# A change to a kernel

A Trainium2 kernel in raw Bass. Each change is traced through the code before it is run; then its result is given, and at the end why.

## The inputs

From the reference program:

~~~python
kernel_name = 'mk_vit_tower_d1_tok_img768_r4_8af5f6'
~~~

The reference program's inputs, by name, type and shape:

~~~text
x: float32 [32, 3, 96, 96]
L0_tok_proj_w: float32 [192, 768]
L0_tok_proj_b: float32 [192]
L0_attn_ww1: float32 [2304, 192]
L0_attn_ww2: float32 [192, 768]
L0_attn_bb2: float32 [192]
L0_attn_sx1: float32 []
L0_attn_zx1: float32 []
L0_attn_sw1: float32 []
L0_attn_zw1: float32 []
L0_attn_sq: float32 []
L0_attn_zq: float32 []
L0_attn_sk: float32 []
L0_attn_zk: float32 []
L0_attn_sa: float32 []
L0_attn_za: float32 []
L0_attn_sv: float32 []
L0_attn_zv: float32 []
L0_attn_sx2: float32 []
L0_attn_zx2: float32 []
L0_attn_sw2: float32 []
L0_attn_zw2: float32 []
L0_ffn_Wg: float32 [192, 4]
L0_ffn_bg: float32 [4]
L0_ffn_W1: float32 [4, 192, 768]
L0_ffn_b1: float32 [4, 768]
L0_ffn_W2: float32 [4, 768, 192]
L0_ffn_b2: float32 [4, 192]
~~~

## The kernel

This version passes the check below. Parts that the changes do not touch are left out, as marked.

~~~python
from contextlib import ExitStack
import concourse.bass as bass
from concourse import mybir
F32 = mybir.dt.float32
BF16 = mybir.dt.bfloat16
F16 = mybir.dt.float16
I16 = mybir.dt.int16
I32 = mybir.dt.int32
U32 = mybir.dt.uint32
ALU = mybir.AluOpType
ACT = mybir.ActivationFunctionType
AX = mybir.AxisListType
P = 128
ROUND = 1.5 * 2.0 ** 23
QMAX = 15.0
EPS = 1e-5
WSCALE = 64.0
YB = 4
NCONST = 3 + 4 + 3 + 4 + 12
X1, W1Q, QQ, KQ, AQ, VQ, X2, W2Q = range(8)
def vit_kernel(nc, patches_d, proj_w_d, proj_b_d, quant_d, ww1_d, ww2_d, bb2_d,
               gate_w_d, gate_b_d, w1_d, b1_d, w2_d, b2_d, out_d):
    _, TT, KE, _ = patches_d.shape
    T = TT * P
    E = proj_w_d.shape[2]
    EC = E // 2
    NTOK = 36
    IMGS = T // NTOK
    PAIRS = IMGS // 2
    HEADS, DH = 12, 64
    INNER = HEADS * DH
    HB = INNER // P
    _, NEXP, HM = b1_d.shape
    HID = HM * P
    CH = 288
    CI = CH // NTOK
    CHUNKS = T // CH
    PPC = PAIRS // CHUNKS
    HT = HEADS * NTOK
    TRI = 3
    TR = TRI * NTOK
    TRIS = HEADS // TRI
    G3 = HEADS // (2 * TRI)
    SG = 2 * TRIS
    SLOT_TILES = (T + NEXP * (P - 1)) // P
    SLOTS = SLOT_TILES * P
    ROW = 2 * E + 4
    QG, VG = HB // 2, PPC
    with ExitStack() as ctx:
        def sb(name, shape, dt=F32):
            return ctx.enter_context(nc.sbuf_tensor(name, shape, dt))
        def sem(name):
            return ctx.enter_context(nc.semaphore(name))
        def psum(name, shape):
            return ctx.enter_context(nc.psum_tensor(name, shape, F32))
        lin_bank = [psum(f"lin_bank{i}", [P, 2, 512]) for i in range(2)]
        score_bank = psum("score_bank", [P, 512])
        probT_bank = psum("probT_bank", [P, 512])
        head_bank = psum("head_bank", [P, 2, 512])
        emb_bank = [head_bank[:, 0], head_bank[:, 1], lin_bank[1][:, 0], lin_bank[1][:, 1]]
        up_bank = [lin_bank[i // 2][:, i % 2] for i in range(4)]
        slotT_bank = [score_bank[:], probT_bank[:]]
        down_bank = [head_bank[:, 0], head_bank[:, 1]]
        patches = sb("patches", [P, TT, KE, P])
        proj_w = sb("proj_w", [P, KE, E])
        proj_b = sb("proj_b", [P, E])
        bb2 = sb("bb2", [P, E])
        quant = sb("quant", [P, 16])
        early = sb("early", [P, 6 * INNER])
        ww1 = early[0:EC].rearrange("p (c n) -> p c n", c=2)
        ww1q = sb("ww1q", [EC, 2, 3 * INNER], BF16)
        ww2 = sb("ww2", [P, HB, E])
        ww2q = sb("ww2q", [P, HB, E], BF16)
        inv = sb("inv", [P, 8])
        zr = sb("zr", [P, 8])
        lo = sb("lo", [P, 8])
        hi = sb("hi", [P, 8])
        fac = sb("fac", [P, 8])
        sxw, rq, rk, rv, cexp, ro, so, tmp = (fac[:, i:i + 1] for i in range(8))
        ident = sb("ident", [P, P])
        identb = sb("identb", [P, P], BF16)
        identh = sb("identh", [P, P], F16)
        before = sb("before", [P, P], BF16)
        ones = sb("ones", [P, P], BF16)
        row = sb("row", [P, TT, ROW])
        row16 = row[:].rearrange("p t n -> p (t n)").bitcast(F16).rearrange("p (t n) -> p t n", t=TT)
        blank = sb("blank", [P, ROW])
# ... lines 88 to 101 left out
        VB = 2 * PPC - 1
# ... lines 103 to 113 left out
        oT = sb("oT", [P, HB, T], BF16)
        xn = sb("xn", [P, 2, E])
        xnT = sb("xnT", [EC, 2, 2, P])
        gate_w = sb("gate_w", [EC, 2, NEXP])
        gate_b = sb("gate_b", [P, NEXP])
        prio = sb("prio", [P, NEXP])
        earlier = sb("earlier", [P, NEXP, NEXP])
        tile_no = sb("tile_no", [P, SLOT_TILES])
        logit = sb("logit", [P, TT, NEXP])
# ... lines 123 to 154 left out
        slots_d = nc.dram_tensor("slots", (SLOTS, ROW), F32).ap()
# ... lines 156 to 168 left out
        hb_ok, xqT_ps, xqT_ok = map(sem, ("hb_ok", "xqT_ps", "xqT_ok"))
        lin_ps, lin_int, q_ok, k_ok, v_ok = map(sem, ("lin_ps", "lin_int", "q_ok", "k_ok", "v_ok"))
        s_ps, mx_ok, dif_ok, ex_ok, den_ok, dens_ok, rden_ok, aint_ok, aq_ok = map(sem, (
            "s_ps", "mx_ok", "dif_ok", "ex_ok", "den_ok", "dens_ok", "rden_ok", "aint_ok", "aq_ok"))
        aT_ps, aT_ok, o_ps, o_int, o_ok = map(sem, ("aT_ps", "aT_ok", "o_ps", "o_int", "o_ok"))
        pr_ps, h2_ok, xn_ok, xhi_ok, xlo_ok, xnT_ps, xnT_ok, gate_ps = map(sem, (
            "pr_ps", "h2_ok", "xn_ok", "xhi_ok", "xlo_ok", "xnT_ps", "xnT_ok", "gate_ps"))
        whi_ok, wlo_ok, route, onehot_ok, count_ps, slot_ok, expert_ok = map(sem, (
            "whi_ok", "wlo_ok", "route", "onehot_ok", "count_ps", "slot_ok", "expert_ok"))
        slotT_ps, slotT_ok, up_ps, g_ok, ghi_ok, glo_ok, down_ps, res_ok, y_ok = map(sem, (
            "slotT_ps", "slotT_ok", "up_ps", "g_ok", "ghi_ok", "glo_ok", "down_ps", "res_ok", "y_ok"))
        STEPS = PAIRS + 7
        def lin_groups(i):
            if i == -1:
                return [("q", 0, n) for n in range(QG)] + [("k", 0, n) for n in range(QG)]
            out = []
            c, r = divmod(i, PPC)
            if i < 2:
                out += [("v", 0, n) for n in range(i * VG // 2, (i + 1) * VG // 2)]
            if c + 1 < CHUNKS:
                if r == 0:
                    out += [("q", c + 1, n) for n in range(QG)]
                if r == 1:
                    out += [("k", c + 1, n) for n in range(QG)]
                if r >= 2:
                    out += [("v", c + 1, n) for n in range((r - 2) * VG // 2, (r - 1) * VG // 2)]
            return out
        def tiles_at(i, delay):
            n = i - delay - 4
            if n < 0 or n % 2 or n // 2 >= PAIRS // 2:
                return []
            n //= 2
            done = [4 * NTOK * x // P for x in (n, n + 1)]
            return list(range(*done))
        lin_no, lin_order = {}, []
        ring = []
        for i in range(-1, STEPS):
            for x in lin_groups(i):
                lin_no[x] = len(lin_order)
                lin_order.append(x)
                ring.append(("lin", lin_no[x]))
            ring += [("proj", t) for t in tiles_at(i, 0)]
            ring += [("xnT", t) for t in tiles_at(i, 3)]
        ring_no = {x: n for n, x in enumerate(ring)}
        SPLITS = [(1, e, c) for e in range(NEXP) for c in range(2)] + [(2, e, c) for e in range(NEXP) for c in range(2)]
        def split_views(n):
            which, e, c = SPLITS[n]
            if which == 1:
                return w1f[:, e, c], w1[:, e, 0, c], w1[:, e, 1, c]
            ms = slice(c * HM // 2, (c + 1) * HM // 2)
            return w2f[:, e, ms], w2[:, e, 0, ms], w2[:, e, 1, ms]
        WCH = [(s, c) for s in range(3) for c in range(2)] + [(3, c) for c in range(2)]
        def weight_views(n):
            s, c = WCH[n]
            if s < 3:
                cols = slice(s * INNER, (s + 1) * INNER)
                return W1Q, ww1[:, c, cols], wint[0:EC, n % 2], ww1q[:, c, cols]
            ms = slice(c * HB // 2, (c + 1) * HB // 2)
            return W2Q, ww2[:, ms], wint[:, n % 2, 0:HB // 2 * E].rearrange("p (m n) -> p m n", n=E), ww2q[:, ms]
        def groups(x):
            return x.rearrange("p (h n) -> p h n", n=NTOK)
        block = ctx.enter_context(nc.Block())
        @block.sync
        def _(sp):
# ... lines 233 to 241 left out
            sp.dma_start(ww2[:], ww2_d).then_inc(ww2_in, 16)
            sp.dma_start(gate_w[:], gate_w_d).then_inc(gate_in, 16)
            sp.dma_start(gate_b[:], gate_b_d.partition_broadcast(P)).then_inc(gate_in, 16)
            sp.wait_ge(emb_ps, TT)
# ... lines 246 to 259 left out
        def _(pool):
            gp = nc.gpsimd
            steps = [0]
            def step(ins):
                steps[0] += 1
                ins.then_inc(pool_step, 1)
                pool.wait_ge(pool_step, steps[0])
# ... lines 267 to 282 left out
            for t in range(TT):
                pool.wait_ge(norm_ok, t + 1)
                gp.tensor_tensor(row[:, t, 0:E], row[:, t, 0:E], bb2[:], ALU.add).then_inc(hb_ok, 1)
            step(gp.memset(blank[:, 0:2 * E], 0.0))
            gp.iota(blank[:, 2 * E:ROW].bitcast(I32), pattern=[[0, 4]], base=T, channel_multiplier=1).then_inc(blank_ok, 1)
# ... lines 288 to 304 left out
            pool.wait_ge(blank_out, 16 * SLOT_TILES)
            pool.wait_ge(xlo_ok, TT)
            pool.wait_ge(xhi_ok, TT)
            pool.wait_ge(slot_ok, 1)
            for t in range(TT):
# ... lines 310 to 321 left out
        def _(act):
            a = nc.scalar
            def weights(n):
                s, w, wi, _ = weight_views(n)
                if n >= 2:
                    act.wait_ge(w_quant, n - 1)
                a.activation(wi, w, ACT.Copy, scale=inv[0:w.shape[0], s:s + 1]).then_inc(w_int, 1)
            def tokens_T(c):
                act.wait_ge(xqT_ps, c + 1)
                off = c * CH % P
                src = score_bank[0:EC, :].bitcast(BF16)[:, 0:2 * 3 * P].rearrange("p (c n) -> p c n", c=2)
                a.copy(xqT[:, :, c * CI:(c + 1) * CI, 0:NTOK],
                       src[:, :, off:off + CH].rearrange("p c (i n) -> p c i n", n=NTOK)).then_inc(xqT_ok, 1)
            def linear(x):
                kind, c, n = x
                j = lin_no[x]
                bank = lin_bank[ring_no[("lin", j)] % 2]
                act.wait_ge(lin_ps, j + 1)
                if kind == "v":
                    p = c * PPC + n
                    if p == 0:
                        act.wait_ge(w_quant, len(WCH))
                    if p >= 2:
                        act.wait_ge(v_ok, p - 1)
                    a.activation(vint[:, p % 2].rearrange("p (s n) -> p s n", s=2), bank[:, :, 0:INNER // 2],
                                 ACT.Copy, scale=rv).then_inc(lin_int, 1)
                    return
                m = 2 * n
                if kind == "k":
                    m += HB
                if c >= 1 and n == 0:
                    act.wait_ge(q_ok if kind == "q" else k_ok, 4 * c if kind == "q" else c)
                a.activation(qkint[:, m:m + 2], bank[:, :, 0:CH], ACT.Copy,
                             scale=rq if kind == "q" else rk).then_inc(lin_int, 1)
            act.wait_ge(scales_ok, 1)
            act.wait_ge(ww1_in, 16)
# ... lines 358 to 368 left out
            for i in range(STEPS):
                if 1 <= i <= len(SPLITS):
# ... lines 371 to 376 left out
                    a.activation(whi, w, ACT.Copy, scale=WSCALE).then_inc(whi_ok, 1)
                if i < PAIRS:
                    b = i % 2
                    act.wait_ge(dif_ok, i + 1)
# ... lines 381 to 383 left out
                p = i - 2
                if 0 <= p < PAIRS:
                    act.wait_ge(o_ps, p + 1)
                    if p >= 4 and p % 2 == 0:
                        act.wait_ge(o_ok, p // 2 - 1)
                    dst = oint[:, p // 2 % 2, :, (p % 2) * 2 * NTOK:(p % 2 + 1) * 2 * NTOK]
                    a.activation(dst.rearrange("p m (r n) -> p r m n", r=2),
                                 head_bank[:, :, 0:HB * NTOK].rearrange("p r (m n) -> p r m n", m=HB),
                                 ACT.Copy, scale=ro).then_inc(o_int, 1)
                for x in lin_groups(i):
                    linear(x)
                for t in tiles_at(i, 2):
                    act.wait_ge(xn_ok, t + 1)
                    a.copy(row16[:, t, 2 * E:3 * E], xn[:, t % 2]).then_inc(xhi_ok, 1)
                p = i - 1
                if 0 <= p < PAIRS:
                    act.wait_ge(aT_ps, p + 1)
                    if p >= 2:
                        act.wait_ge(o_ps, p - 1)
                    a.copy(aT[:, p % 2], probT_bank[:, 0:HT // 2].bitcast(BF16)).then_inc(aT_ok, 1)
                for t in tiles_at(i, 3):
                    act.wait_ge(xnT_ps, t + 1)
                    if t >= 2:
                        act.wait_ge(gate_ps, t - 1)
                    a.copy(xnT[:, t % 2], lin_bank[ring_no[("xnT", t)] % 2][0:EC, 0, 0:2 * P].rearrange(
                        "p (c n) -> p c n", c=2)).then_inc(xnT_ok, 1)
            act.wait_ge(const_ok, 1)
            a.activation(warm[:], nhalf[0:1], ACT.Gelu)
            act.wait_ge(b12_in, 32)
            act.wait_ge(expert_ok, 1)
            for j in range(SLOT_TILES):
                e = act.value_load(expert[0:1, j:j + 1], min_val=0, max_val=NEXP - 1)
                for m in range(HM):
                    n = j * HM + m
# ... lines 418 to 423 left out
        def _(dve):
            d = nc.vector
            steps = [0]
            def step(ins):
                steps[0] += 1
                ins.then_inc(setup, 1)
                dve.wait_ge(setup, steps[0])
            def mul(out, x, y):
                step(d.tensor_tensor(out, x, y, ALU.mult))
            d.memset(score_bank[:], 0.0).then_inc(psum_clear, 1)
            d.memset(probT_bank[:], 0.0).then_inc(psum_clear, 1)
            dve.wait_ge(quant_in, 16)
            scl, zero = quant[:, 0:8], quant[:, 8:16]
# ... lines 437 to 447 left out
            mul(ro, tmp, inv[:, X2:X2 + 1])
            d.tensor_tensor(so, scl[:, X2:X2 + 1], scl[:, W2Q:W2Q + 1], ALU.mult).then_inc(scales_ok, 1)
            dve.wait_ge(scales_ok, 1)
            def clip(out, x, s, n=P, base=0):
                return d.tensor_scalar(out, x, lo[base:base + n, s:s + 1], hi[base:base + n, s:s + 1],
                                       ALU.max, ALU.min)
            def weights(n):
                s, w, wi, wq = weight_views(n)
                dve.wait_ge(w_int, n + 1)
                clip(wq, wi, s, w.shape[0]).then_inc(w_quant, 1)
            def moments(t, n):
                d.bn_stats(stats[:, n % 2], row[:, t, 0:E]).then_inc(stat_ok, 1)
            def variance(t, n):
                dve.wait_ge(stat_ok, n + 1)
                d.bn_aggr(mv[:, t], stats[:, n % 2]).then_inc(aggr_ok, 1)
            def guard(t, n):
                dve.wait_ge(aggr_ok, n + 1)
                d.tensor_scalar(veps[:, t:t + 1], mv[:, t, 1:2], EPS, None, ALU.add).then_inc(var_ok, 1)
            def quant_tokens(t):
                dve.wait_ge(rstd_ok, t + 1)
                d.tensor_tensor(rscale[:, t:t + 1], rstd[:, t:t + 1], inv[:, X1:X1 + 1], ALU.mult).then_inc(rscale_ok, 1)
                dve.wait_ge(rscale_ok, t + 1)
                d.tensor_scalar(xint[:, t % 2], row[:, t, 0:E], mv[:, t, 0:1], rscale[:, t:t + 1],
                                ALU.subtract, ALU.mult).then_inc(norm_ok, 1)
                dve.wait_ge(norm_ok, t + 1)
                clip(xq[:, t], xint[:, t % 2], X1).then_inc(xq_ok, 1)
            def linear(x):
                kind, c, n = x
                dve.wait_ge(lin_int, lin_no[x] + 1)
                if kind == "q":
                    if c >= 2:
                        dve.wait_ge(s_ps, (c - 1) * PPC)
                    if c == 0:
                        dve.wait_ge(qpad_ok, 1)
                    for g in range(G3):
                        for upper in range(2):
                            rows = slice(DH * upper, DH * upper + DH)
                            clip(q[rows, c % 2, g, :, upper:upper + 11:5], qkint[rows, TRI * g:TRI * (g + 1)].rearrange(
                                     "p t (i n) -> p i t n", n=NTOK), QQ, DH, DH * upper).then_inc(q_ok, 1)
                elif kind == "k":
                    if c >= 2:
                        dve.wait_ge(s_ps, (c - 1) * PPC)
                    clip(k[:, c % 2], qkint[:, HB:2 * HB], KQ).then_inc(k_ok, 1)
                else:
                    p = c * PPC + n
                    if p >= VB:
                        dve.wait_ge(o_ps, p - VB + 1)
                    clip(v[:, p % VB], vint[:, p % 2], VQ).then_inc(v_ok, 1)
            def clips_of(i):
                return [x for x in lin_groups(i) if x[0] == "v" or x[2] == QG - 1]
            for t in range(TT):
                dve.wait_ge(emb_ps, t + 1)
                if t == 0:
                    dve.wait_ge(bias_in, 16)
                d.tensor_tensor(row[:, t, 0:E], emb_bank[t % 4][:, 0:E], proj_b[:], ALU.add).then_inc(h_ok, 1)
                dve.wait_ge(h_ok, t + 1)
                moments(t, t)
# ... lines 505 to 511 left out
            for n in range(TT - 2, len(WCH)):
                weights(n)
            for x in clips_of(-1):
                linear(x)
            for i in range(STEPS):
                new, old = i < PAIRS, 0 <= i - 1 < PAIRS
                b, p = i % 2, i - 1
                ob = p % 2
                if new:
                    dve.wait_ge(s_ps, i + 1)
                    d.tensor_reduce(mx[0:TR, b], groups(score_bank[0:TR, 0:SG * NTOK]), AX.X, ALU.max).then_inc(mx_ok, 1)
                if old:
                    dve.wait_ge(ex_ok, p + 1)
                    d.tensor_reduce(den[0:TR, ob], groups(ex[0:TR, ob]), AX.X, ALU.add).then_inc(den_ok, 1)
                if new:
                    dve.wait_ge(mx_ok, i + 1)
                    if i >= 2:
                        dve.wait_ge(ex_ok, i - 1)
                    d.tensor_tensor(groups(dif[0:TR, b]), groups(score_bank[0:TR, 0:SG * NTOK]),
                                    mx[0:TR, b].unsqueeze(2).to_broadcast([TR, SG, NTOK]),
                                    ALU.subtract).then_inc(dif_ok, 1)
                if old:
                    dve.wait_ge(den_ok, p + 1)
                    d.tensor_scalar(dens[0:TR, ob], den[0:TR, ob], scl[0:TR, AQ:AQ + 1], None,
                                    ALU.mult).then_inc(dens_ok, 1)
                for t in tiles_at(i, 1):
                    dve.wait_ge(pr_ps, t + 1)
                    dve.wait_ge(hb_ok, t + 1)
                    d.scalar_tensor_tensor(row[:, t, 0:E], lin_bank[ring_no[("proj", t)] % 2][:, 0, 0:E], so,
                                           row[:, t, 0:E], ALU.mult, ALU.add).then_inc(h2_ok, 1)
                if old:
                    dve.wait_ge(dens_ok, p + 1)
                    d.reciprocal(rden[0:TR, ob], dens[0:TR, ob]).then_inc(rden_ok, 1)
                for t in tiles_at(i, 1):
                    dve.wait_ge(h2_ok, t + 1)
                    moments(t, TT + t)
                if old:
                    dve.wait_ge(rden_ok, p + 1)
                    d.tensor_tensor(groups(aint[0:TR, ob]), groups(ex[0:TR, ob]),
                                    rden[0:TR, ob].unsqueeze(2).to_broadcast([TR, SG, NTOK]),
                                    ALU.mult).then_inc(aint_ok, 1)
                for t in tiles_at(i, 1):
                    variance(t, TT + t)
                clipped = clips_of(i - 1) if i else []
                for x in clipped[:1]:
                    linear(x)
                if old:
                    dve.wait_ge(aint_ok, p + 1)
                    if p >= 2:
                        dve.wait_ge(aT_ps, p - 1)
                    clip(aq[0:TR, ob], aint[0:TR, ob], AQ, TR).then_inc(aq_ok, 1)
                for t in tiles_at(i, 1):
                    guard(t, TT + t)
                for x in clipped[1:]:
                    linear(x)
                n = i - 4
                if n >= 0 and n % 2 == 0 and n // 2 < PAIRS // 2:
                    n //= 2
                    dve.wait_ge(o_int, 2 * n + 2)
                    clip(oT[:, :, n * 4 * NTOK:(n + 1) * 4 * NTOK], oint[:, n % 2], X2).then_inc(o_ok, 1)
                for t in tiles_at(i, 3):
                    dve.wait_ge(xhi_ok, t + 1)
                    d.tensor_tensor(row16[:, t, 3 * E:4 * E], xn[:, t % 2], row16[:, t, 2 * E:3 * E],
                                    ALU.subtract).then_inc(xlo_ok, 1)
                for t in tiles_at(i, 2):
                    dve.wait_ge(rstd_ok, TT + t + 1)
                    if t >= 2:
                        dve.wait_ge(xnT_ps, t - 1)
                        dve.wait_ge(xlo_ok, t - 1)
                    d.tensor_scalar(xn[:, t % 2], row[:, t, 0:E], mv[:, t, 0:1], rstd[:, t:t + 1],
                                    ALU.subtract, ALU.mult).then_inc(xn_ok, 1)
                if 2 <= i < 2 + len(SPLITS):
                    w, whi, wlo = split_views(i - 2)
                    dve.wait_ge(whi_ok, i - 1)
                    d.scalar_tensor_tensor(wlo, w, WSCALE, whi, ALU.mult, ALU.subtract).then_inc(wlo_ok, 1)
            routed = [0]
            def rstep(ins):
                routed[0] += 1
                ins.then_inc(route, 1)
                dve.wait_ge(route, routed[0])
            def each_expert(x, n=TT):
                return x.unsqueeze(2).to_broadcast([P, n, NEXP])
            def each_tile(x, n=TT):
                return x.unsqueeze(1).to_broadcast([P, n, NEXP])
            dve.wait_ge(gate_in, 32)
            dve.wait_ge(const_ok, NCONST)
            dve.wait_ge(gate_ps, TT)
            rstep(d.tensor_tensor(logit[:], score_bank[:, HT:HT + TT * NEXP].rearrange("p (t e) -> p t e", e=NEXP),
                                  each_tile(gate_b[:]), ALU.add))
            rstep(d.tensor_reduce(best[:], logit[:], AX.X, ALU.max))
            rstep(d.tensor_tensor(isbest[:], logit[:], each_expert(best[:]), ALU.is_equal))
            rstep(d.tensor_tensor(logit[:], isbest[:], each_tile(prio[:]), ALU.mult))
            rstep(d.tensor_reduce(best[:], logit[:], AX.X, ALU.max))
            d.tensor_tensor(onehot[:, 0:TT], logit[:], each_expert(best[:]), ALU.is_equal).then_inc(onehot_ok, 1)
            dve.wait_ge(onehot_ok, 1)
            dve.wait_ge(count_ps, 1)
            counts = lin_bank[0][:, 0, 0:(TT + 1) * NEXP].rearrange("p (t e) -> p t e", e=NEXP)
            rstep(d.tensor_scalar(ntile[:], counts[:, TT], 1.0 / P, (P - 1) / 2 / P, ALU.mult, ALU.add))
            rstep(d.tensor_scalar(ntile[:], ntile[:], ROUND, ROUND, ALU.add, ALU.subtract))
            rstep(d.tensor_tensor(prod[:], earlier[:], each_tile(ntile[:], NEXP), ALU.mult))
            rstep(d.tensor_reduce(first[:], prod[:], AX.X, ALU.add))
            rstep(d.scalar_tensor_tensor(place[:], each_tile(first[:]), float(P), counts[:, 0:TT], ALU.mult, ALU.add))
            rstep(d.tensor_tensor(place[:], place[:], onehot[:, 0:TT], ALU.mult))
            rstep(d.tensor_reduce(slot_f[:], place[:], AX.X, ALU.add))
            d.tensor_copy(slot[:], slot_f[:]).then_inc(slot_ok, 1)
            rstep(d.tensor_tensor(started[:], each_expert(tile_no[:], SLOT_TILES), each_tile(first[:], SLOT_TILES),
                                  ALU.is_ge))
            rstep(d.tensor_reduce(expert_f[:], started[:], AX.X, ALU.add))
            d.tensor_scalar(expert[:], expert_f[:], -1.0, None, ALU.add).then_inc(expert_ok, 1)
            def slots_T(j):
                dve.wait_ge(slotT_ps, j + 1)
                if j >= 3:
                    dve.wait_ge(up_ps, (j - 2) * HM)
                d.tensor_copy(xT[:, j % 3], slotT_bank[j % 2][0:EC, 0:2 * P].bitcast(F16).rearrange(
                    "p (s n) -> p s n", s=4)).then_inc(slotT_ok, 1)
            def finish(j):
                e = dve.value_load(expert[0:1, j:j + 1], min_val=0, max_val=NEXP - 1)
                d.tensor_tensor(hres[:, j % 2], xs[:, j, 0:E], b2[:, bass.ds(e, 1), :].rearrange("p e n -> p (e n)"),
                                ALU.add).then_inc(res_ok, 1)
                dve.wait_ge(res_ok, j + 1)
                dve.wait_ge(down_ps, j + 1)
                if j >= YB:
                    dve.wait_ge(stored[j % YB], 16 * (j // YB))
                d.scalar_tensor_tensor(yo[:, j % YB], down_bank[j % 2][:, 0:E], 1.0 / WSCALE, hres[:, j % 2],
                                       ALU.mult, ALU.add).then_inc(y_ok, 1)
            dve.wait_ge(expert_ok, 1)
            dve.wait_ge(b12_in, 32)
            slots_T(0)
            slots_T(1)
            for j in range(SLOT_TILES):
# ... lines 642 to 645 left out
                dve.wait_ge(ghi_ok, j + 1)
                d.tensor_tensor(gs[:, j % 2, 1], g[:, j % 2], gs[:, j % 2, 0], ALU.subtract).then_inc(glo_ok, 1)
                if j + 2 < SLOT_TILES:
                    slots_T(j + 2)
                if j >= 1:
                    finish(j - 1)
            finish(SLOT_TILES - 1)
        @block.tensor
        def _(pe):
            mm = nc.tensor.matmul
            def embed(t):
                pe.wait_ge(patch_in[t], 16)
                if t >= 4:
                    pe.wait_ge(h_ok, t - 3)
                for kc in range(KE):
                    last = mm(emb_bank[t % 4][:, 0:E], patches[:, t, kc], proj_w[:, kc], start=kc == 0, stop=kc == KE - 1)
                last.then_inc(emb_ps, 1)
            def tokens_T(c):
                pe.wait_ge(xq_ok, c * CH // P + 3)
                if c >= 1:
                    pe.wait_ge(xqT_ok, c)
                out = score_bank[0:EC, :].bitcast(BF16)[:, 0:2 * 3 * P].rearrange("p (c n) -> p c n", c=2)
                for x in range(3):
                    t = c * CH // P + x
                    for h in range(2):
                        last = nc.tensor.transpose(out[:, h, x * P:(x + 1) * P], xq[:, t, h * EC:(h + 1) * EC], identb[:])
                last.then_inc(xqT_ps, 1)
            def ring_free(n):
                if n < 2:
                    return
                kind, m = ring[n - 2]
                pe.wait_ge({"lin": lin_int, "proj": h2_ok, "xnT": xnT_ok}[kind], m + 1)
            def linear(x):
                kind, c, n = x
                r = ring_no[("lin", lin_no[x])]
                bank = lin_bank[r % 2]
                ring_free(r)
                if n == 0:
                    pe.wait_ge(xqT_ok, c + 1)
                    pe.wait_ge(w_quant, {"q": 2, "k": 4, "v": 6}[kind])
                for half in range(2):
                    for kc in range(2):
                        if kind == "v":
                            p, w0 = c * PPC + n, 2 * INNER + half * INNER // 2
                            last = mm(bank[:, half, 0:INNER // 2], xqT[:, kc, 2 * p:2 * p + 2, :].rearrange("p i n -> p (i n)"),
                                      ww1q[:, kc, w0:w0 + INNER // 2], start=kc == 0, stop=kc == 1)
                        else:
                            m = 2 * n + half + (HB if kind == "k" else 0)
                            last = mm(bank[:, half, 0:CH], ww1q[:, kc, m * P:(m + 1) * P],
                                      xqT[:, kc, c * CI:(c + 1) * CI, 0:NTOK], start=kc == 0, stop=kc == 1)
                last.then_inc(lin_ps, 1)
            def scores(p):
                c, r = divmod(p, PPC)
                if r == 0:
                    pe.wait_ge(q_ok, 4 * c + 4)
                    pe.wait_ge(k_ok, c + 1)
                for par in range(2):
                    i = 2 * r + par
                    cols = slice(i * NTOK, (i + 1) * NTOK)
                    for g in range(G3):
                        for tri in range(2):
                            s0 = ((par * G3 + g) * 2 + tri) * NTOK
                            for x in range(2):
                                part = 2 * tri + x
                                last = mm(score_bank[0:TR, s0:s0 + NTOK], q[:, c % 2, g, i, part * TRI:(part + 1) * TRI].rearrange(
                                              "p s n -> p (s n)"),
                                          k[:, c % 2, TRI * g + tri + x, cols], start=x == 0, stop=x == 1)
                last.then_inc(s_ps, 1)
            def probs_T(p):
                pe.wait_ge(aq_ok, p + 1)
                if p >= 1:
                    pe.wait_ge(aT_ok, p)
                dst = probT_bank[:, 0:HT // 2].bitcast(BF16)
                for n in range(TRIS):
                    for par in range(2):
                        sg = par * TRIS + n
                        last = nc.tensor.transpose(dst[64 * par:64 * par + NTOK, n * TR:(n + 1) * TR],
                                                   aq[0:TR, p % 2, sg * NTOK:(sg + 1) * NTOK], identb[0:TR, 0:TR])
                last.then_inc(aT_ps, 1)
            def attend(p):
                pe.wait_ge(aT_ok, p + 1)
                pe.wait_ge(v_ok, p + 1)
                if p >= 1:
                    pe.wait_ge(o_int, p)
                for m in range(HB):
                    for hp in range(2):
                        for par in range(2):
                            rows = slice(64 * par, 64 * par + NTOK)
                            h = 2 * m + hp
                            last = mm(head_bank[64 * hp:64 * hp + 64, par, m * NTOK:(m + 1) * NTOK],
                                      v[rows, p % VB, h * DH:(h + 1) * DH],
                                      aT[rows, p % 2, h * NTOK:(h + 1) * NTOK], start=True, stop=True)
                last.then_inc(o_ps, 1)
            def project(t):
                r = ring_no[("proj", t)]
                ring_free(r)
                pe.wait_ge(o_ok, -(-(t + 1) * P // (4 * NTOK)))
                pe.wait_ge(w_quant, len(WCH))
                for m in range(HB):
                    last = mm(lin_bank[r % 2][:, 0, 0:E], oT[:, m, t * P:(t + 1) * P], ww2q[:, m], start=m == 0,
                              stop=m == HB - 1)
                last.then_inc(pr_ps, 1)
            def norm_T(t):
                r = ring_no[("xnT", t)]
                ring_free(r)
                pe.wait_ge(xn_ok, t + 1)
                for c in range(2):
                    last = nc.tensor.transpose(lin_bank[r % 2][0:EC, 0, c * P:(c + 1) * P],
                                               xn[:, t % 2, c * EC:(c + 1) * EC], ident[:])
                last.then_inc(xnT_ps, 1)
            def gate(t):
                pe.wait_ge(xnT_ok, t + 1)
                pe.wait_ge(gate_in, 32)
                for c in range(2):
                    last = mm(score_bank[:, HT + t * NEXP:HT + (t + 1) * NEXP], xnT[:, t % 2, c], gate_w[:, c],
                              start=c == 0, stop=c == 1)
                last.then_inc(gate_ps, 1)
            pe.wait_ge(proj_in, 16)
            pe.wait_ge(psum_clear, 2)
            for t in range(5):
                embed(t)
            pe.wait_ge(ident_ok, 3)
            tokens_T(0)
            for t in range(5, 7):
# ... lines 770 to 772 left out
                embed(t)
            pe.wait_ge(h_ok, TT)
            for x in lin_groups(-1):
                linear(x)
            tokens_T(2)
            tokens_T(3)
            pe.wait_ge(xqT_ok, CHUNKS)
            scores(0)
            for i in range(STEPS):
                if i < PAIRS:
                    pe.wait_ge(dif_ok, i + 1)
                for t in tiles_at(i, 4):
                    gate(t)
                if i + 1 < PAIRS:
                    scores(i + 1)
                if 0 <= i - 2 < PAIRS:
                    attend(i - 2)
                for x in lin_groups(i):
                    linear(x)
                if 0 <= i - 1 < PAIRS:
                    probs_T(i - 1)
                for t in tiles_at(i, 0):
                    project(t)
                for t in tiles_at(i, 3):
                    norm_T(t)
            pe.wait_ge(onehot_ok, 1)
            pe.wait_ge(const_ok, NCONST)
            pe.wait_ge(xnT_ok, TT)
            count = lin_bank[0][:, 0, 0:(TT + 1) * NEXP]
            mm(count, before[:], onehot[:].rearrange("p t e -> p (t e)"), start=True, stop=False)
            for t in range(TT):
                last = mm(count[:, (t + 1) * NEXP:].rearrange("p (t e) -> p t e", e=NEXP), ones[:],
                          onehot[:, t:t + 1].to_broadcast([P, TT - t, NEXP]), start=False, stop=t == TT - 1)
            last.then_inc(count_ps, 1)
            def slots_T(j):
                pe.wait_ge(xs_in[j], 16)
                if j >= 2:
                    pe.wait_ge(slotT_ok, j - 1)
                out = slotT_bank[j % 2][0:EC, 0:2 * P].bitcast(F16).rearrange("p (s n) -> p s n", s=4)
                for s in range(4):
                    last = nc.tensor.transpose(out[:, s], xs16[:, j, 2 * E + s * EC:2 * E + (s + 1) * EC], identh[:])
                last.then_inc(slotT_ps, 1)
            PARTS = [(0, 0), (0, 1), (1, 0)]
            def up(j, e):
                pe.wait_ge(slotT_ok, j + 1)
                for m in range(HM):
                    n = j * HM + m
                    if n >= 4:
                        pe.wait_ge(g_ok, n - 3)
                    for x, (sw, sx) in enumerate(PARTS):
                        for c in range(2):
                            last = mm(up_bank[n % 4][:, 0:P], w1[:, bass.ds(e, 1), sw, c, m * P:(m + 1) * P].rearrange(
                                          "p e n -> p (e n)"), xT[:, j % 3, 2 * sx + c],
                                      start=x == 0 and c == 0, stop=x == 2 and c == 1)
                    last.then_inc(up_ps, 1)
            def down(j, e):
                pe.wait_ge(glo_ok, j + 1)
                if j >= 2:
                    pe.wait_ge(y_ok, j - 1)
                for x, (sg, sw) in enumerate(PARTS):
                    for m in range(HM):
                        last = mm(down_bank[j % 2][:, 0:E], gs[:, j % 2, sg, m],
                                  w2[:, bass.ds(e, 1), sw, m, :].rearrange("p e n -> p (e n)"),
                                  start=x == 0 and m == 0, stop=x == 2 and m == HM - 1)
                last.then_inc(down_ps, 1)
            pe.wait_ge(wlo_ok, len(SPLITS))
            pe.wait_ge(expert_ok, 1)
# ... lines 840 to 851 left out
_OUT = ((32, 36, 192), "float32")
def kernel(**inputs):
# ... lines 854 to 869 left out
    def rows(w, r):
        return w.reshape(w.shape[0] // r, r, w.shape[1]).transpose(1, 0, 2)
# ... lines 872 to 888 left out
    for name, arr in arrays.items():
        sent[f"in_{name}"] = np.ascontiguousarray(arr)
        args.append(nc.dram_tensor(f"in_{name}", arr.shape, mybir.dt.from_np(arr.dtype), kind="ExternalInput").ap())
    args.append(nc.dram_tensor("out_0", (tok, emb), F32, kind="ExternalOutput").ap())
# ... lines 893 to 896 left out
~~~

## The check

Each version is built for the chip and then run in the instruction-level simulator with its race detector on. The run must end, and the outputs must be finite and agree with the reference within bounds. A version can fail by a data race, a semaphore race, a deadlock, NaN or inf, wrong values, a read of memory that it has not written, or a refusal by the build. The simulator fills memory that was never written with NaN and refuses most reads of bytes that still belong to an earlier tile. The race detector takes semaphore waits and drains, with what follows from them, as order. Queue order serves between TensorE's matmuls and transposes, except in the row-tile case below; on another engine it does not order a compute instruction's write after an earlier compute instruction's read, whatever the distance. It also counts as data races, when nothing orders them, two engines on one PSUM bank and 32-partition quadrant, reads included; two matmuls from different row tiles of one tiling mode into one bank and quadrant; and two Pool instructions in which different Q7 cores both read or both write the same 16 partitions, the cores being counted from each operand's start partition. A wait on an engine's compute instruction covers its earlier compute instructions. Most reads of SBUF or PSUM bytes last written under another tensor's name are refused, padding included.

## Change 1, to the kernel above

~~~diff
--- before.py
+++ after.py
@@ -57,6 +57,8 @@
         score_bank = psum("score_bank", [P, 512])
         probT_bank = psum("probT_bank", [P, 512])
         head_bank = psum("head_bank", [P, 2, 512])
+        proj_bank = probT_bank[:, 256:256 + E]
+        xnT_bank = head_bank[:, 0, 256:512]
         emb_bank = [head_bank[:, 0], head_bank[:, 1], lin_bank[1][:, 0], lin_bank[1][:, 1]]
         up_bank = [lin_bank[i // 2][:, i % 2] for i in range(4)]
         slotT_bank = [score_bank[:], probT_bank[:]]
@@ -201,15 +203,10 @@
             done = [4 * NTOK * x // P for x in (n, n + 1)]
             return list(range(*done))
         lin_no, lin_order = {}, []
-        ring = []
         for i in range(-1, STEPS):
             for x in lin_groups(i):
                 lin_no[x] = len(lin_order)
                 lin_order.append(x)
-                ring.append(("lin", lin_no[x]))
-            ring += [("proj", t) for t in tiles_at(i, 0)]
-            ring += [("xnT", t) for t in tiles_at(i, 3)]
-        ring_no = {x: n for n, x in enumerate(ring)}
         SPLITS = [(1, e, c) for e in range(NEXP) for c in range(2)] + [(2, e, c) for e in range(NEXP) for c in range(2)]
         def split_views(n):
             which, e, c = SPLITS[n]
@@ -335,7 +332,7 @@
             def linear(x):
                 kind, c, n = x
                 j = lin_no[x]
-                bank = lin_bank[ring_no[("lin", j)] % 2]
+                bank = lin_bank[j % 2]
                 act.wait_ge(lin_ps, j + 1)
                 if kind == "v":
                     p = c * PPC + n
@@ -405,7 +402,7 @@
                     act.wait_ge(xnT_ps, t + 1)
                     if t >= 2:
                         act.wait_ge(gate_ps, t - 1)
-                    a.copy(xnT[:, t % 2], lin_bank[ring_no[("xnT", t)] % 2][0:EC, 0, 0:2 * P].rearrange(
+                    a.copy(xnT[:, t % 2], xnT_bank[0:EC].rearrange(
                         "p (c n) -> p c n", c=2)).then_inc(xnT_ok, 1)
             act.wait_ge(const_ok, 1)
             a.activation(warm[:], nhalf[0:1], ACT.Gelu)
@@ -537,7 +534,7 @@
                 for t in tiles_at(i, 1):
                     dve.wait_ge(pr_ps, t + 1)
                     dve.wait_ge(hb_ok, t + 1)
-                    d.scalar_tensor_tensor(row[:, t, 0:E], lin_bank[ring_no[("proj", t)] % 2][:, 0, 0:E], so,
+                    d.scalar_tensor_tensor(row[:, t, 0:E], proj_bank, so,
                                            row[:, t, 0:E], ALU.mult, ALU.add).then_inc(h2_ok, 1)
                 if old:
                     dve.wait_ge(dens_ok, p + 1)
@@ -670,16 +667,12 @@
                     for h in range(2):
                         last = nc.tensor.transpose(out[:, h, x * P:(x + 1) * P], xq[:, t, h * EC:(h + 1) * EC], identb[:])
                 last.then_inc(xqT_ps, 1)
-            def ring_free(n):
-                if n < 2:
-                    return
-                kind, m = ring[n - 2]
-                pe.wait_ge({"lin": lin_int, "proj": h2_ok, "xnT": xnT_ok}[kind], m + 1)
             def linear(x):
                 kind, c, n = x
-                r = ring_no[("lin", lin_no[x])]
-                bank = lin_bank[r % 2]
-                ring_free(r)
+                j = lin_no[x]
+                bank = lin_bank[j % 2]
+                if j >= 2:
+                    pe.wait_ge(lin_int, j - 1)
                 if n == 0:
                     pe.wait_ge(xqT_ok, c + 1)
                     pe.wait_ge(w_quant, {"q": 2, "k": 4, "v": 6}[kind])
@@ -737,20 +730,20 @@
                                       aT[rows, p % 2, h * NTOK:(h + 1) * NTOK], start=True, stop=True)
                 last.then_inc(o_ps, 1)
             def project(t):
-                r = ring_no[("proj", t)]
-                ring_free(r)
+                if t >= 1:
+                    pe.wait_ge(h2_ok, t)
                 pe.wait_ge(o_ok, -(-(t + 1) * P // (4 * NTOK)))
                 pe.wait_ge(w_quant, len(WCH))
                 for m in range(HB):
-                    last = mm(lin_bank[r % 2][:, 0, 0:E], oT[:, m, t * P:(t + 1) * P], ww2q[:, m], start=m == 0,
+                    last = mm(proj_bank, oT[:, m, t * P:(t + 1) * P], ww2q[:, m], start=m == 0,
                               stop=m == HB - 1)
                 last.then_inc(pr_ps, 1)
             def norm_T(t):
-                r = ring_no[("xnT", t)]
-                ring_free(r)
+                if t >= 1:
+                    pe.wait_ge(xnT_ok, t)
                 pe.wait_ge(xn_ok, t + 1)
                 for c in range(2):
-                    last = nc.tensor.transpose(lin_bank[r % 2][0:EC, 0, c * P:(c + 1) * P],
+                    last = nc.tensor.transpose(xnT_bank[0:EC, c * P:(c + 1) * P],
                                                xn[:, t % 2, c * EC:(c + 1) * EC], ident[:])
                 last.then_inc(xnT_ps, 1)
             def gate(t):
@@ -779,20 +772,19 @@
             pe.wait_ge(xqT_ok, CHUNKS)
             scores(0)
             for i in range(STEPS):
-                if i < PAIRS:
+                if i + 1 < PAIRS:
                     pe.wait_ge(dif_ok, i + 1)
-                for t in tiles_at(i, 4):
-                    gate(t)
-                if i + 1 < PAIRS:
                     scores(i + 1)
                 if 0 <= i - 2 < PAIRS:
                     attend(i - 2)
+                for t in tiles_at(i, 0):
+                    project(t)
                 for x in lin_groups(i):
                     linear(x)
+                for t in tiles_at(i, 4):
+                    gate(t)
                 if 0 <= i - 1 < PAIRS:
                     probs_T(i - 1)
-                for t in tiles_at(i, 0):
-                    project(t)
                 for t in tiles_at(i, 3):
                     norm_T(t)
             pe.wait_ge(onehot_ok, 1)
~~~

### Trace

1. The diff, hunk by hunk.
 - New names: `proj_bank = probT_bank[:, 256:256 + E]` and `xnT_bank = head_bank[:, 0, 256:512]`, views of existing PSUM tensors.
 - `ring` and `ring_no` go; `lin_order` stays.
 - ACT `linear`: bank becomes `lin_bank[j % 2]`.
 - ACT copy of `xnT` reads `xnT_bank[0:EC]`.
 - DVE residual add reads `proj_bank`.
 - PE `ring_free` goes; `linear` waits `lin_int >= j - 1` from j = 2.
 - PE `project` waits `h2_ok >= t` and writes `proj_bank`; `norm_T` waits `xnT_ok >= t` and writes `xnT_bank`.
 - PE main loop: the `dif_ok` wait is now under `i + 1 < PAIRS`, `gate` moves after `scores` and `linear`, and `project` moves before `linear`.

2. Sizes. The output is 32 x 36 x 192, so T = 1152, TT = 9, E = 192, EC = 96, IMGS = 32, PAIRS = 16, CHUNKS = 4, PPC = 4, HT = 432, STEPS = 23. `proj_bank` covers fp32 columns 256 to 447 of one 512-column bank. `probs_T` uses `0:HT // 2`, columns 0 to 215. `xnT_bank` covers columns 256 to 511 of the first bank of `head_bank`; `attend` uses columns 0 to 215. No bytes overlap. `xnT_bank[0:EC]` is 96 x 256, and two transposes of 128 columns fill it. Shapes and engines are legal: PE writes PSUM, ACT and DVE read it.

3. Linear ring. Group j reuses the bank of j - 2, and `lin_int >= j - 1` means j - 2 has been evacuated. ACT uses the same `j % 2`. Each lin tensor spans two banks, and the two halves are separate tensors. At the end, `count` writes `lin_bank[0]`. Its `xnT_ok >= TT` wait follows ACT's lin reads, which come earlier on ACT. This closes.

4. Accumulation bits. `project` runs m = 0 to 5 back to back with `start` on m = 0. The Trainium skill says that such a first matmul clears bits of the whole bank on its quadrants. No other accumulation is open in `probT_bank`, since `probs_T` consists of transposes. `attend` starts and stops each matmul, and `gate` and `scores` each finish their group in PE order. No value is harmed.

5. Deadlock? `tiles_at(4, 0)` gives [0]. `project(0)` waits `o_ok >= ceil(128/144) = 1`, from DVE step 4, which waits `o_int >= 2`, fed by `attend(1)` at PE step 3. DVE step 4 before that needs `aT_ps >= 2` and clips from `lin_groups(3)`, all earlier on PE. The last case, i = 18, has tiles [7, 8]: `project(8)` waits `h2_ok >= 8`, from tile 7's add at DVE step 19. That step needs `pr_ps >= 8`, raised by `project(7)`. DVE step 18 needs `o_int >= 16`, from `attend(15)` at PE step 17. No cycle is found in the printed lines.

6. `project` against ACT's earlier read of `probT_bank`. At PE step 4, `attend(2)` waits `aT_ok >= 3`, so ACT's copy for pair 2 is over before `project(0)` writes. For i = 18 the last copy, pair 15, was covered by `attend(15)`. This closes.

7. DVE's read of `proj_bank` against the next `probs_T`. Does anything keep them apart? PE step 4 is now: `scores(5)`, `attend(2)`, `project(0)` raising `pr_ps` to 1, linears, then `probs_T(3)`. `probs_T(3)` writes `probT_bank` partitions 0-35 and 64-99 after `aq_ok >= 4` and `aT_ok >= 3`. `aq_ok` 4 comes from DVE step 4.
 DVE reads `proj_bank` at step 5, over all 128 partitions. Its waits up to there are `s_ps >= 6` (`scores(5)`, ahead of `project(0)`), `ex_ok >= 5`, its own `mx_ok`, `ex_ok >= 4`, `den_ok >= 5`, `pr_ps >= 1` and `hb_ok >= 1`. `pr_ps` covers PE only up to `project(0)`. `ex_ok` 5 depends on `dif_ok` 5, and the exponent block stands ahead of the step-4 `aT` copy in ACT's loop. None names `aT_ps >= 4`; DVE's `aT_ps` wait at step 5 is `p - 1 = 3` and stands after the add.
 In the other direction, `probs_T(3)` does not wait for `h2_ok`. `project(1)` does, but it is later. So a PE write and a DVE read meet unordered in one bank and in quadrants 0, 1, 2 and 3 (0-35 and 64-99 touch all four). Disjoint columns do not help: the Trainium skill's PSUM page says that a different address in the same bank and quadrant still collides.

8. The same read against ACT. `a.copy(aT[:, 1], probT_bank[:, 0:HT // 2]...)` for pair 3 runs in ACT step 4 after `aT_ps >= 4`. It waits `aT_ps` and `o_ps`, neither tied to `h2_ok`, and DVE's add waits on no `aT_ok`. Two readers on different engines in one bank also count in the check. This follows to a second conflict.

9. `gate` after `scores`. At PE step 8, `scores(9)` raises `s_ps` to 10, and DVE step 9 may then run `tensor_reduce` and the subtraction on `score_bank[0:TR]`. `gate(0)` now comes later on PE, writing `score_bank` columns 432 to 439 or thereabouts over 128 partitions, with waits only on `xnT_ok >= 1` and `gate_in`. The old order had `dif_ok >= i + 1` before `gate` and `scores` after it, so DVE was not reading then. Now neither `mx_ok` nor `dif_ok` for pair 9 is waited for before `gate(0)`. This is another unordered bank conflict.

10. `norm_T` in `head_bank`. At PE step 7, `attend(5)` fills both banks, and ACT reads them for `o_int` 6. `norm_T(0)` then waits `xn_ok >= 1` (DVE step 6), while `probs_T(6)` waits `aT_ok >= 6`, from ACT step 6, before that `o_int` read. The step-7 linears wait for earlier groups' `lin_int` (`j - 1`), also raised in earlier ACT steps. No printed wait covers ACT's read, so a PE write and an ACT read may meet here too.

11. Weighing. Left-out ACT lines hold the exponent work; its semaphore is raised ahead of the step-4 `aT` copy, and the deciding waits on DVE and PE are printed. First met is the conflict of steps 7 and 8 at `proj_bank`, around DVE step 5, absent from the ordering on any schedule. `gate` at step 8 and `norm_T` at step 7 follow. No deadlock or build fault comes before it. The forecast is a data race by PSUM bank conflict.

Verdict before the run: it fails with a data race (chance of passing: 3 in 100).

### Result

The version failed with a data race.

~~~text
PsumBankConflict: PSUM bank conflict (core 0): PE WRITE(probT_bank) and the earlier DVE READ(probT_bank) both use PSUM bank 5, partitions 0-31, and nothing orders them: the earlier instruction is DVE instruction #143 and engine PE is only synchronized with DVE instructions through #137.
Prior Instruction I-1607 : DVE TensorScalarPtr wait:S[hb_ok]>=1 out=[dt.float32@row_set:[[3492, 128], [1, 192]]] in=[dt.float32@probT_bank_set+256:[[512, 128], [1, 192]], dt.float32@fac_set+6:[[8, 128], [1, 1]], dt.float32@row_set:[[3492, 128], [1, 192]]] op0=AluOpType.mult reverse0=False op1=AluOpType.add reverse1=False apply_transpose=False is_tensor_scalar_addr=False is_scalar_tensor_tensor=True is_tensor_tensor_scan=False negate_second_output=False  update:S[h2_ok]++1
Current Instruction I-2818 :  PE Matmult wait:S[aT_ok]>=3 out=[dt.bfloat16@probT_bank_set:[[1024, 36], [1, 108]]] in=[dt.bfloat16@identb_set:[[128, 108], [1, 108]], dt.bfloat16@aq_set+288:[[576, 108], [1, 36]]] start_tensor_calc=True stop_tensor_calc=True is_transpose=True tile_size=(128, 64) tile_position=(0, 0) 
~~~

## Trying a fix

Step 7 found it: I-1607, DVE #143, is tile 0's add; I-2818, with `aT_ok` >= 3 and `aq` offset 288, is `probs_T(3)`, synchronized only through #137. Steps 9 and 10 name two siblings; the next `attend` also misses ACT's `xnT` read. Each needs a wait.

~~~diff
--- before.py
+++ after.py
@@ -777,4 +777,6 @@
                     scores(i + 1)
                 if 0 <= i - 2 < PAIRS:
+                    for t in tiles_at(i - 1, 3):
+                        pe.wait_ge(xnT_ok, t + 1)
                     attend(i - 2)
                 for t in tiles_at(i, 0):
@@ -783,8 +785,12 @@
                     linear(x)
                 for t in tiles_at(i, 4):
+                    pe.wait_ge(dif_ok, min(i + 2, PAIRS))
                     gate(t)
                 if 0 <= i - 1 < PAIRS:
+                    for t in tiles_at(i, 0):
+                        pe.wait_ge(h2_ok, t + 1)
                     probs_T(i - 1)
                 for t in tiles_at(i, 3):
+                    pe.wait_ge(o_int, min(i - 1, PAIRS))
                     norm_T(t)
             pe.wait_ge(onehot_ok, 1)
~~~

Each shared bank now passes from reader to writer by a wait: `h2_ok` before `probs_T`, `dif_ok` before `gate`, `o_int` before `norm_T`, `xnT_ok` before `attend`. ACT's `aT` copy follows through `aT_ps`. The new risk is a deadlock. DVE step i + 1 reaches its add with `scores(i + 1)` and the exponent of step i, both ahead of `probs_T(i - 1)`. Caps at `PAIRS` keep the counts reachable. Left-out ACT waits are the remaining doubt, so a pass is likely. Chance of passing: 88 in 100.

The patched version passed the check.

The pass confirms that the four waits together order the shared banks and close no cycle; none was tested alone, and the patched version was not run on a chip. The patch cures the fault. It gives up the overlap of `probs_T(i - 1)` with the add of the tile projected in that step. `gate` could instead stand before `scores(i + 1)`, behind its old `dif_ok` wait; that order was not run with the new banks. Where the exponent stands rests on left-out ACT lines.

## Why change 1 failed

The check and the Trainium skill's PSUM page both go by bank and quadrant, so disjoint columns do not help. The old kernel kept projection in `lin_bank`, where `ring_free` waited for `h2_ok` before reuse; that wait went with the ring. In the change only the next `project` waits for `h2_ok`; `probs_T`, which writes the same bank before it, does not. The page says a TensorE write beside a VectorE read raises `PSUM_COLLISION` and that colliding readers mostly get wrong data, so the result on a chip can be wrong when the two overlap.

The trace in hindsight. The forecast was right. Step 7 decided it, and the result settles that pair; steps 8 to 10 were not run as failures. Step 3 is false in "the two halves are separate tensors": `[P, 2, 512]` makes both halves one tensor, while the two `lin_bank` entries are separate. Step 9's "432 to 439 or thereabouts" guesses `NEXP`, which is 4 by the printed shape of `L0_ffn_b1`, so the columns are 432 to 435; the conflict does not depend on it. Steps 7 and 11 lean on left-out ACT lines for where `ex_ok` rises.

In the patched version the `h2_ok` wait also comes before the ACT copy of step 8, since that copy waits for the transposes. Steps 9 and 10 are met by waits for `dif_ok` before `gate` and `o_int` before `norm_T`. Step 10 stops at ACT's read for `o_int`; ACT's later read of `xnT_bank` against the next `attend` needed `xnT_ok` as well.

To carry over. When a PSUM result moves into the unused columns of a bank another stage writes, check that every two accesses by different engines to one bank and 32-partition quadrant are ordered, one way or the other, whatever the columns. That includes two reads. List the waits removed with the old buffer scheme.
